# A change to a kernel

A Trainium2 kernel in raw Bass. Each change is traced through the code before it is run; then its result is given, and at the end why.

## The inputs

From the reference program:

~~~python
kernel_name = 'mk_flamingo_gated_d2_seqx_r8_112fb4'
~~~

The reference program's inputs, by name, type and shape:

~~~text
x: float32 [64, 64, 128]
ctx_1024: float32 [64, 64, 128]
g_xattn: float32 [2]
g_ffn: float32 [2]
L0_xattn_wq: float32 [128, 128]
L0_xattn_wk: float32 [128, 128]
L0_xattn_wv: float32 [128, 128]
L0_xattn_wo_w: float32 [128, 128]
L0_xattn_wo_b: float32 [128]
L0_ffn_gate_w: float32 [64, 128]
L0_ffn_gate_bias: float32 [64]
L0_ffn_Wg: float32 [64, 88, 128]
L0_ffn_Wu: float32 [64, 88, 128]
L0_ffn_Wd: float32 [64, 128, 88]
L0_ffn_Sg: float32 [176, 128]
L0_ffn_Su: float32 [176, 128]
L0_ffn_Sd: float32 [128, 176]
L1_xattn_W_q: float32 [128, 128]
L1_xattn_b_q: float32 [128]
L1_xattn_W_k: float32 [128, 128]
L1_xattn_b_k: float32 [128]
L1_xattn_W_v: float32 [128, 128]
L1_xattn_b_v: float32 [128]
L1_xattn_W_o: float32 [128, 128]
L1_xattn_b_o: float32 [128]
L1_ffn_Wg: float32 [128, 8]
L1_ffn_W1: float32 [8, 128, 512]
L1_ffn_b1: float32 [8, 512]
L1_ffn_W2: float32 [8, 512, 128]
L1_ffn_b2: float32 [8, 128]
~~~

## The kernel

This version passes the check below. Parts that the changes do not touch are left out, as marked.

~~~python
import numpy as np
from contextlib import ExitStack
import concourse.bass as bass
from concourse import mybir
ALU = mybir.AluOpType
ACT = mybir.ActivationFunctionType
AX = mybir.AxisListType
F32 = mybir.dt.float32
F32R = mybir.dt.float32r
BF16 = mybir.dt.bfloat16
P = 128
BATCH, SEQ, D = 64, 64, 128
TOK = BATCH * SEQ
# ... lines 14 to 16 left out
GB = 4
GTOK = GB * SEQ
GROUPS = TOK // GTOK
LAGS = 8
# ... lines 21 to 29 left out
CHUNKS = (ROUTED[0] + -(-SHARED // P), ROUTED[1])
CW = (3 * P, 2 * P)
# ... lines 32 to 34 left out
FTOK = 512
FGROUPS = TOK // FTOK
C_ID, C_JM, C_HM, C_COS, C_SIN, C_BAND, C_TRI, C_END = 0, 128, 130, 134, 198, 262, 326, 390
# ... lines 38 to 55 left out
def spread_rows():
    row = np.arange(P)
    sel0 = (row % STRIP_E)[:, None] == (np.arange(STRIP_E * I0) // I0)[None, :]
    sel1 = (np.arange(2 * E1) % E1)[:, None] == (np.arange(E1 * P) // P)[None, :]
    return sel0.astype(np.float32), sel1.astype(np.float32)
def build(nc, A, out):
    x_dram = A["x"].rearrange("b s d -> (b s) d").rearrange("(t p) d -> p t d", p=P)
    out_dram = out.rearrange("b s d -> (b s) d").rearrange("(t p) d -> p t d", p=P)
    with ExitStack() as ctx:
        def sb(name, shape, dt=F32):
            return ctx.enter_context(nc.sbuf_tensor(name, shape, dt))
        def sem(name):
            return ctx.enter_context(nc.semaphore(name))
        bank = [ctx.enter_context(nc.psum_tensor(f"bank{i}", [P, 512], F32)) for i in range(8)]
        score = bank[0:4]
        w0, w1, w2, w3 = bank[4:8]
        x = sb("x", [P, TOK])
        xn2T = sb("xn2T", [P, TOK])
        rwT = sb("rwT", [P, TOK], F32R)
        cst = sb("cst", [P, C_END])
# ... lines 76 to 78 left out
        weights = sb("weights", [P, CHUNKS[0] * CW[0]])
        sel = sb("sel", [P, STRIP_E * I0], F32R)
        sel1 = sel[0:2 * E1, 0:E1 * P]
        gates = sb("gates", [P, 4])
# ... lines 83 to 95 left out
        with nc.sbuf_tensor("arena", [P, 6144], F32) as arena:
            pass
        ctxT = arena[:, 0:1024].rearrange("p (u b c s) -> p u b c s", u=2, b=GB, c=2)
# ... lines 99 to 106 left out
        xnT = arena[:, 1024:1536].rearrange("p (u n) -> p u n", u=2)
        rope = arena[:, 1536:2560].rearrange("p (u n) -> p u n", u=4)
        kr = sb("kr", [P, GTOK])
        km = arena[:, 2560:4608].rearrange("p (u b h s) -> p u b h s", u=2, b=GB, h=4)
        qT = arena[:, 4608:5120].rearrange("p (u n) -> p u n", u=2)
# ... lines 112 to 116 left out
        on = arena[:, 5120:5632].rearrange("p (u t e) -> p u t e", u=2, t=2)
        aT = sb("aT", [P, GTOK])
        xb = sb("xb", [P, 2, GTOK])
# ... lines 120 to 130 left out
        gsum = sb("gsum", [P, 16])
        cmp = sb("cmp", [P, 2, P])
        rank = sb("rank", [P, 16])
        masked = sb("masked", [P, 2 * E0])
        top8 = sb("top8", [P, 2, 8])
        rest = sb("rest", [P, 2 * E0])
        wsel = sb("wsel", [P, 2 * E0])
        wsum = sb("wsum", [P, 2])
        rw = sb("rw", [P, 4 * E0])
        rwr = sb("rwr", [P, 2 * E0], F32R)
        s_const = sem("s_const"); s_x = sem("s_x"); s_ffw = sem("s_ffw"); s_sel = sem("s_sel")
        s_setup = sem("s_setup"); s_half = sem("s_half"); s_ones = sem("s_ones")
        s_out = sem("s_out")
        def layer_semaphores(L):
            names = (
                "weights", "tanh", "prep",
                "stats", "varp", "rstd", "xn", "xt", "xt_copied", "kp", "k_read", "k_roped", "k_masked",
                "qp", "q_read", "q_done", "vp", "v_masked", "v_done",
                "scores", "max_done", "shifted", "probs", "pt", "pt_copied", "op", "rden", "o_done",
                "at", "at_copied", "xb", "y", "resid", "stats2", "varp2", "rstd2", "xn2", "x2t", "x2t_copied",
                "x2_kept", "lg", "lg_read", "route_v", "route_p", "p2v", "v2p", "rt", "rt_copied", "a2v", "v2a", "chain",
                "x_hi", "x_lo", "w_hi", "w_lo", "gate", "up", "spread", "act", "prod", "hid", "h_hi", "h_lo", "down",
                "y_copied", "yt", "x_done")
            S = {name: sem(f"{name}{L}") for name in names}
            S["ctx"] = [sem(f"ctx_loaded{L}_{i}") for i in range(2)]
# ... lines 156 to 158 left out
        layers = [layer_semaphores(0), layer_semaphores(1)]
        block = ctx.enter_context(nc.Block())
        def first(value, n):
            return isinstance(value, int) and value == n
        held = {}
        def hold(eng, semaphore, value):
            eng.wait_ge(semaphore, value)
            if not isinstance(value, int):
                n = held.setdefault((eng.engine, semaphore.name), len(held))
                if eng.engine == mybir.EngineType.Pool:
                    eng.tensor_tensor(idle[:, n:n + 1], mhalf[:, 0:1], mhalf[:, 1:2], ALU.add)
                else:
                    eng.tensor_copy(idle[:, n:n + 1], cst[:, 0:1])
        def slots(eng, step):
            def has_group(j):
                return [0 <= j - lag < GROUPS for lag in range(LAGS)]
            for j in range(LAGS):
                step(j, j % 2, *has_group(j))
            with eng.Fori(0, (GROUPS - LAGS) // 2) as i:
                for h in range(2):
                    step(i * 2 + LAGS + h, h, *has_group(LAGS))
            for j in range(GROUPS, GROUPS + LAGS - 1):
                step(j, j % 2, *has_group(j))
        def pairs(eng, group):
            group(0, 0)
            with eng.Fori(0, (FGROUPS - 2) // 2) as i:
                group(i * 2 + 1, 1)
                group(i * 2 + 2, 0)
            group(FGROUPS - 1, 1)
# ... lines 188 to 198 stand in the diff
                sp.dma_start(wv[:], A[pre + "wv"]).then_inc(S["weights"], 16)
                sp.dma_start(wo[:], A[pre + "wo"]).then_inc(S["weights"], 16)
                r = A[pre + "router"]
                sp.dma_start(wr[:, 0:r.shape[1]], r).then_inc(S["weights"], 16)
                sp.dma_start(brow[:, 0, :], A[pre + "bo"].rearrange("(a n) -> a n", a=1).to_broadcast([P, P])).then_inc(S["weights"], 16)
                if L == 0:
                    sp.dma_start(brow[:, 1, 0:E0], A["L0_ffn_gate_bias"].rearrange("(a n) -> a n", a=1).to_broadcast([P, E0])).then_inc(S["weights"], 16)
                else:
# ... lines 207 to 220 stand in the diff
                sp.dma_start(b2[h * E1:(h + 1) * E1, :], A["L1_ffn_b2"]).then_inc(s_ffw, 16)
# ... lines 222 to 228 stand in the diff
            def attention(L):
                S = layers[L]
                pe.wait_ge(s_setup, 3)
                pe.wait_ge(S["weights"], N_SMALL[L])
                if L:
                    pe.wait_ge(layers[0]["x_done"], FGROUPS)
                def step(j, par, n, f, m, v, b, c, r, k):
                    F, M, V, B, C, K = j - 1, j - 2, j - 3, j - 4, j - 5, j - 7
                    odd = 1 - par
                    def peeled(*js):
                        return isinstance(j, int) and j in js
                    def scores(u, half):
# ... lines 241 to 243 left out
                        if half == 0 and not first(M, 0):
                            pe.wait_ge(S["probs"], M * 4 + (u - 3))
                        rows = slice(32 * u, 32 * u + 32)
                        for bb in range(half * 2, half * 2 + 2):
                            out = score[u][bb % 2 * SEQ:(bb % 2 + 1) * SEQ, half * 256:(half + 1) * 256]
                            mm = pe.matmul(out, qT[rows, par, bb * SEQ:(bb + 1) * SEQ], km[rows, par, bb, :, :],
                                           start=half == 0, stop=False, skip_group_check=True)
                        if L == 0 and half:
                            mm = pe.matmul(score[u][:, :], idb[:], band[:].unsqueeze(1).to_broadcast([P, 8, 64]),
# ... lines 253 to 255 left out
                    def shift(u):
                        pe.wait_ge(S["max_done"], M * 4 + (u + 1))
                        pe.matmul(score[u][:, :], idr[:], nmax[:, u, :].unsqueeze(2).to_broadcast([P, 8, 64]),
# ... lines 259 to 269 left out
                    def values(u):
# ... lines 271 to 274 left out
                        if not (u == 0 and first(V, 0)):
                            pe.wait_ge(S["o_done"], V * 4 + u)
                        for pair in range(4):
                            h = u * 4 + pair % 2 * 2
                            for b2 in range(2):
                                mm = pe.matmul(w[b2 * SEQ:(b2 + 1) * SEQ, pair * 2 * VW:(pair + 1) * 2 * VW],
                                               work2[:, u % 2, pair * P + b2 * SEQ:pair * P + (b2 + 1) * SEQ],
                                               vm[:, odd, pair // 2 * 2 + b2, h:h + 2, :], start=True, stop=True,
                                               skip_group_check=True)
                        mm.then_inc(S["op"], 1)
                    def turn_x():
                        pe.wait_ge(S["xn"], F + 1)
                        if not v and not first(F, 0):
                            pe.wait_ge(S["q_read"], F)
                        for t in range(2):
                            mm = pe.transpose(w0[:, t * P:(t + 1) * P], xn[:, odd, t, :], ident)
                        mm.then_inc(S["xt"], 1)
                    def project(n, w, rhs, done):
                        for h in range(2 - L):
                            mm = pe.matmul(w[:, h * GTOK:(h + 1) * GTOK], wq[:, n, h * P:(h + 1) * P], rhs,
# ... lines 295 to 301 stand in the diff
                        pe.wait_ge(S["k_read"], F + 1)
                        project(0, w0, xnT[:, odd, :], S["qp"])
                    def project_v():
                        if c:
                            pe.wait_ge(S["lg_read"], C + 1)
                        elif b:
                            pe.wait_ge(S["resid"], B + 1)
                        elif not first(F, 0):
                            pe.wait_ge(S["v_masked"], F)
                        for bb in range(GB):
                            mm = pe.matmul(w1[:, bb * P:(bb + 1) * P], ctxT[:, odd, bb, :, :], wv[:], start=True, stop=True)
                        mm.then_inc(S["vp"], 1)
                    def back_attn():
                        pe.wait_ge(S["o_done"], B * 4 + 4)
                        if peeled(GROUPS + 2, GROUPS + 3):
# ... lines 317 to 319 left out
                        for t in range(2):
                            mm = pe.transpose(w1[:, t * P:(t + 1) * P], on[:, par, t, :], ident)
                        mm.then_inc(S["at"], 1)
                    def back_out():
                        pe.wait_ge(S["at_copied"], B + 1)
# ... lines 325 to 327 left out
                    def back_turn():
                        pe.wait_ge(S["xn2"], C + 1)
                        if b:
                            pe.wait_ge(S["resid"], B + 1)
# ... lines 332 to 342 left out
                    def back_weights():
                        E = (E0, E1)[L]
                        pe.wait_ge(S["route_v"], K + 1)
                        if f:
                            pe.wait_ge(S["q_read"], F + 1)
# ... lines 348 to 351 left out
                        mm.then_inc(S["rt"], 1)
# ... lines 353 to 357 left out
                    if v: values(0); turn(1)
# ... lines 359 to 364 left out
                    if v: values(1); turn(2)
# ... lines 366 to 368 left out
                    if v: values(2)
# ... lines 370 to 374 left out
                    if v: values(3)
# ... lines 376 to 379 left out
            def mixture(L):
                S = layers[L]
                chunks, routed, lag = CHUNKS[L], ROUTED[L], DLAG[L]
                pe.wait_ge(s_ffw, (2 * 16, 6 * 16)[L])
                pe.wait_ge(s_sel, 16 * (L + 1))
                pe.wait_ge(S["x2_kept"], GROUPS)
                pe.wait_ge(S["rt_copied"], GROUPS)
                pe.wait_ge(S["x2t_copied"], GROUPS)
                pe.wait_ge(S["o_done"], GROUPS * 4)
# ... lines 389 to 395 left out
                def down(g, c, ring):
                    pe.wait_ge(S["h_lo"], g * chunks + (c + 1))
                    if c == 0:
                        if not first(g, 0):
# ... lines 400 to 406 left out
                def turn_back(g):
                    pe.wait_ge(S["y_copied"], g + 1)
                    if not first(g, 0):
                        pe.wait_ge(S["x_done"], g)
                    for t in range(4):
                        mm = pe.transpose(bank[7][:, t * P:(t + 1) * P], ysb[:, t * P:(t + 1) * P], cst[:, C_ID:C_ID + P])
                    mm.then_inc(S["yt"], 1)
                def group(g, u):
                    k0 = g * chunks
                    x_parts = [xin[:, u, a, :] for a in range(2)]
                    for c in range(chunks):
                        used = not first(g, 0) or c >= 2
# ... lines 419 to 421 left out
                        pe.wait_ge(S["w_lo"], k0 + (c + 1))
                        if used:
                            pe.wait_ge(S["act"], k0 + (c - 1))
                        split_product(bank[c % 2][:, :], parts(slot, 0), x_parts, True, True).then_inc(S["gate"], 1)
                        if L == 0:
                            if used:
                                pe.wait_ge(S["prod"], k0 + (c - 1))
                            split_product(bank[2 + c % 2][:, :], parts(slot, 1), x_parts, True, True).then_inc(S["up"], 1)
                        if c < routed:
                            if used:
                                pe.wait_ge(S["hid"], k0 + (c - 1))
# ... lines 433 to 441 left out
                        elif not first(g, 0):
                            down(g - 1, chunks - lag + c, 1 - u)
                        if c == lag + 1 and not first(g, 0):
                            turn_back(g - 1)
                pairs(pe, group)
                for c in range(chunks - lag, chunks):
                    down(FGROUPS - 1, c, 1)
                turn_back(FGROUPS - 1)
            for L in range(2):
                attention(L)
                mixture(L)
        @block.scalar
        def _(act):
# ... lines 455 to 472 stand in the diff
                    def exps(u):
                        act.wait_ge(S["shifted"], M * 4 + (u + 1))
                        act.activation(work[:, u, :], score[u][:, :], ACT.Exp, scale=scale).then_inc(S["probs"], 1)
                    def keep_weights():
                        act.wait_ge(S["rt"], K + 1)
                        act.activation(rwT[0:2 * E, bass.ds(K * GTOK, GTOK)], w0[0:2 * E, 0:GTOK], ACT.Copy).then_inc(S["rt_copied"], 1)
                    def copy_attn():
                        act.wait_ge(S["at"], B + 1)
                        act.activation(aT[:], w1[:, 0:GTOK], ACT.Copy).then_inc(S["at_copied"], 1)
                    def copy_xn():
                        act.wait_ge(S["xt"], F + 1)
                        act.activation(xnT[:, odd, :], w0[:, 0:GTOK], ACT.Copy).then_inc(S["xt_copied"], 1)
                    def copy_xn2():
# ... lines 486 to 488 left out
                        act.activation(ysb[:, 0:GTOK], w1[:, 0:GTOK], ACT.Copy).then_inc(S["x2t_copied"], 1)
                    def mask_keys():
                        if L == 0:
                            act.wait_ge(S["k_roped"], F + 1)
                        else:
                            act.wait_ge(S["kp"], F + 1)
                            if first(F, 0):
                                act.wait_ge(S["prep"], 1)
                        for h in range(4):
                            if L == 0:
                                a = act.activation(km[:, odd, :, h, :], kr[:].rearrange("p (b s) -> p b s", s=SEQ), ACT.Copy,
                                                   scale=cst[:, C_HM + h:C_HM + h + 1])
                            else:
                                a = act.activation(km[:, odd, :, h, :], w0[:, 0:GTOK].rearrange("p (b s) -> p b s", s=SEQ), ACT.Identity,
                                                   bias=bk4[:, h:h + 1], scale=cst[:, C_HM + h:C_HM + h + 1])
                        a.then_inc(S["k_masked"], 1)
                    def read_logits():
                        if L == 1 and not first(C, 0):
                            act.wait_ge(S["p2v"], C)
                        act.wait_ge(S["lg"], C + 1)
                        if L == 0:
                            act.activation(sg[:], w1[:, 0:2 * E0], ACT.Exp, scale=-1.0).then_inc(S["lg_read"], 1)
                        else:
                            act.activation(sg[:, 0:2 * E1], w1[:, 0:2 * E1], ACT.Copy).then_inc(S["lg_read"], 1)
# ... lines 513 to 519 stand in the diff
                    if m: exps(0)
                    if f: copy_xn()
                    if v: copy_turned(2)
                    if m: exps(1)
                    if f and L == 1: mask_keys()
                    if c: copy_xn2()
                    if v: copy_turned(3)
# ... lines 527 to 536 left out
                last = FGROUPS * chunks
                act.wait_ge(s_ffw, (2 * 16, 6 * 16)[L])
                act.wait_ge(S["x2_kept"], GROUPS)
                act.wait_ge(S["rt_copied"], GROUPS)
                act.wait_ge(S["at"], GROUPS)
                act.wait_ge(S["lg"], GROUPS)
                def split_input(g, u):
                    if not (first(g, 0) or first(g, 1)):
                        act.wait_ge(S["down"], (g - 1) * chunks)
                    act.activation(xin[:, u, 0, :], xn2T[:, bass.ds(g * FTOK, FTOK)], ACT.Copy).then_inc(S["x_hi"], 1)
                    act.activation(xin[0:2 * E, u, 2, :], rwT[0:2 * E, bass.ds(g * FTOK, FTOK)].bitcast(F32), ACT.Copy).then_inc(S["x_hi"], 1)
                def split_weights(n, c, slot):
                    if not (isinstance(n, int) and n < RING[L]):
                        act.wait_ge(S["down"], n - (RING[L] - 1))
                    act.activation(wsplits[L][:, slot % RING[L], 0, 0:CW[L]], weights[:, c * CW[L]:(c + 1) * CW[L]],
                                   ACT.Copy).then_inc(S["w_hi"], 1)
                def split_hidden(n, c):
                    act.wait_ge(S["hid"], n + 1)
                    if not (isinstance(n, int) and n < 2):
                        act.wait_ge(S["down"], n - 1)
                    act.activation(hsplit[:, c % 2, 0, :], work2[:, c % 2, :], ACT.Copy).then_inc(S["h_hi"], 1)
                def copy_sum(g):
                    act.wait_ge(S["down"], (g + 1) * chunks)
                    if not first(g, 0):
                        act.wait_ge(S["yt"], g)
                    act.activation(ysb[:], bank[6][:, :], ACT.Copy).then_inc(S["y_copied"], 1)
                def group(g, u):
                    k0 = g * chunks
                    if first(g, 0):
# ... lines 566 to 568 left out
                    for c in range(chunks):
                        if c + AHEAD[L] < chunks or not first(g, FGROUPS - 1):
                            split_weights(k0 + (c + AHEAD[L]), (c + AHEAD[L]) % chunks, u * chunks + c + AHEAD[L])
                        if c == DLAG[L] and not first(g, 0):
                            copy_sum(g - 1)
                        act.wait_ge(S["gate"], k0 + (c + 1))
                        if not first(g, 0) or c >= 2:
                            act.wait_ge(S["hid" if L else "prod"], k0 + (c - 1))
# ... lines 577 to 581 left out
                        if not first(g, 0) or c >= 1:
                            split_hidden(k0 + (c - 1), c - 1)
                        if c == chunks // 2 and not first(g, FGROUPS - 1):
                            split_input(g + 1, 1 - u)
                pairs(act, group)
                split_hidden(last - 1, chunks - 1)
                copy_sum(FGROUPS - 1)
        @block.vector
        def _(dve):
            dve.wait_ge(s_const, 16)
# ... lines 592 to 604 stand in the diff
                                      brow[:, 1, :].rearrange("p (n t d) -> p n t d", t=2, d=HD),
                                      cst[:, C_JM:C_JM + 2].unsqueeze(1).unsqueeze(3).to_broadcast([P, 8, 2, HD]), ALU.mult)
                dve.tensor_scalar(bk4[:], cst[:, C_HM:C_HM + 4], bcol[:, 1:2] if L else 0.0, None, ALU.mult).then_inc(S["prep"], 1)
                def step(j, par, n, f, m, v, b, c, r, k):
# ... lines 609 to 614 stand in the diff
                        hold(dve, S["stats"], j + 1)
                        for t in range(2):
                            a = dve.bn_aggr(mv[:, par, t, :], st[:, par, t, :])
                        a.then_inc(S["varp"], 1)
                    def norm_apply():
                        dve.wait_ge(S["rstd"], j * 2 + 2)
                        for t in range(2):
                            a = dve.tensor_scalar(xn[:, par, t, :], x[:, bass.ds(j * GTOK + t * P, P)],
                                                  mv[:, par, t, 0:1], rs[:, par, t:t + 1], ALU.subtract, ALU.mult)
                        a.then_inc(S["xn"], 1)
                    def max_rows(u):
                        dve.wait_ge(S["scores"], M * 4 + (u + 1))
                        dve.tensor_reduce(nmax[:, u, :], score[u][:].rearrange("p (a k) -> p a k", k=SEQ), AX.X, ALU.max,
                                          negate=True).then_inc(S["max_done"], 1)
                    def outs(u):
# ... lines 630 to 632 left out
                        dve.reciprocal(rden[:, odd, :, :], o[:, :, :, HD]).then_inc(S["rden"], 1)
                        dve.wait_ge(S["rden"], V * 4 + (u + 1))
                        dve.tensor_tensor(on[:, odd, :, 32 * u:32 * u + 32].rearrange("p t (h d) -> p t h d", d=HD),
                                          o[:, :, :, 0:HD], rden[:, odd, :, :].unsqueeze(3).to_broadcast([P, 2, 4, HD]),
                                          ALU.mult).then_inc(S["o_done"], 1)
                    def rotate(n, w, ready, read):
                        dve.wait_ge(ready, F + 1)
                        if n == 0:
                            if not first(F, 0):
                                dve.wait_ge(S["k_roped"], F)
                        else:
                            if not first(F, 0):
                                dve.wait_ge(S["q_done"], F)
                        for h in range(2):
                            a = dve.tensor_tensor(rope[:, 2 * n + h, :].rearrange("p (b s) -> p b s", s=SEQ),
                                                  w[:, h * GTOK:(h + 1) * GTOK].rearrange("p (b s) -> p b s", s=SEQ),
                                                  cst[:, C_COS + 64 * h:C_COS + 64 * h + 64].unsqueeze(1).to_broadcast([P, GB, 64]),
                                                  ALU.mult)
                        a.then_inc(read, 1)
                    def mask_values():
                        dve.wait_ge(S["vp"], F + 1)
                        dve.tensor_tensor(vm[:, odd, :, :, 0:HD].rearrange("p b (n t) d -> p (b n) t d", t=2),
                                          w1[:].rearrange("p (n t d) -> p n t d", t=2, d=HD),
                                          cst[:, C_JM:C_JM + 2].unsqueeze(1).unsqueeze(3).to_broadcast([P, GB * 8, 2, HD]),
                                          ALU.mult).then_inc(S["v_masked"], 1)
                    def residual():
                        dve.wait_ge(S["y"], B + 1)
                        dve.wait_ge(S["xb"], B + 1)
                        xs = x[:, bass.ds(B * GTOK, GTOK)]
                        dve.scalar_tensor_tensor(xs, w1[:, 0:GTOK], gates[:, L:L + 1], xb[:, par, :], ALU.mult, ALU.add).then_inc(S["resid"], 1)
                        hold(dve, S["resid"], B + 1)
                        for t in range(2):
                            a = dve.bn_stats(st2[:, t, :], x[:, bass.ds(B * GTOK + t * P, P)])
                        a.then_inc(S["stats2"], 1)
                        hold(dve, S["stats2"], B + 1)
                        for t in range(2):
                            a = dve.bn_aggr(mv2[:, par, t, :], st2[:, t, :])
                        a.then_inc(S["varp2"], 1)
                    def norm2_apply():
                        dve.wait_ge(S["rstd2"], C * 2 + 2)
                        for t in range(2):
                            a = dve.tensor_scalar(xn2[:, t, :], x[:, bass.ds(C * GTOK + t * P, P)],
                                                  mv2[:, odd, t, 0:1], rs2[:, odd, t:t + 1], ALU.subtract, ALU.mult)
# ... lines 676 to 682 left out
                    def score_three():
                        dve.wait_ge(S["v2a"], C * 3 + 2)
                        dve.tensor_tensor(choice[:].rearrange("p (t e) -> p t e", e=E0), sc[:].rearrange("p (t e) -> p t e", e=E0),
                                          brow[:, 1, 0:E0].unsqueeze(1).to_broadcast([P, 2, E0]), ALU.add).then_inc(S["v2a"], 1)
                    def score_four():
                        hold(dve, S["v2a"], C * 3 + 3)
# ... lines 689 to 691 left out
                    def score_logits():
# ... lines 693 to 696 left out
                        dve.tensor_tensor(choice[:, 0:2 * E1].rearrange("p (t e) -> p t e", e=E1), lg,
                                          top8[:, 0, 0:2].unsqueeze(2).to_broadcast([P, 2, E1]), ALU.subtract).then_inc(S["v2a"], 1)
# ... lines 699 to 712 left out
                    def pick_three():
                        dve.wait_ge(S["chain"], R * links + 2)
                        dve.scalar_tensor_tensor(ws, rest[:], MASKED * 0.5, sc[:], ALU.is_lt, ALU.mult).then_inc(S["chain"], 1)
                    def pick_best_two():
                        dve.wait_ge(S["a2v"], R + 1)
                        dve.wait_ge(S["p2v"], R + 1)
                        dve.tensor_tensor(ws, sc[:, 0:2 * E], masked[:, 0:2 * E], ALU.mult).then_inc(S["chain"], 1)
# ... lines 720 to 729 left out
                    def weigh_four():
                        hold(dve, S["chain"], R * links + links - 2)
                        dve.scalar_tensor_tensor(wt, wt, (RSCALE, 1.0)[L], wsum[:].unsqueeze(2).to_broadcast([P, 2, E]),
                                                 ALU.mult, ALU.mult).then_inc(S["chain"], 1)
# ... lines 734 to 736 left out
                    def weigh_six():
# ... lines 738 to 740 left out
                        if not first(R, 0):
                            dve.wait_ge(S["rt"], R)
                        dve.tensor_copy(parts[:, :, 0, :], kept.bitcast(F32).rearrange("p (t e) -> p t e", e=strip))
                        dve.tensor_tensor(parts[:, :, 1, :], ws.rearrange("p (t e) -> p t e", e=strip),
                                          kept.bitcast(F32).rearrange("p (t e) -> p t e", e=strip),
                                          ALU.subtract).then_inc(S["route_v"], 1)
                    def bias_queries():
                        dve.wait_ge(S["qp"], F + 1)
                        dve.tensor_scalar(qT[:, odd, :], w0[:, 0:GTOK], bcol[:, 0:1], None, ALU.add).then_inc(S["q_done"], 1)
# ... lines 750 to 782 left out
                dve.wait_ge(S["pt_copied"], GROUPS * 4)
                def split_input(g, u):
                    dve.wait_ge(S["x_hi"], g * 2 + 2)
                    dve.tensor_tensor(xin[:, u, 1, :], xn2T[:, bass.ds(g * FTOK, FTOK)], xin[:, u, 0, :].bitcast(F32),
                                      ALU.subtract).then_inc(S["x_lo"], 1)
                def split_hidden(n, c):
                    dve.wait_ge(S["h_hi"], n + 1)
                    dve.tensor_tensor(hsplit[:, c % 2, 1, :], work2[:, c % 2, :], hsplit[:, c % 2, 0, :].bitcast(F32),
                                      ALU.subtract).then_inc(S["h_lo"], 1)
                def add_sum(g):
                    dve.wait_ge(S["yt"], g + 1)
                    xs = x[:, bass.ds(g * FTOK, FTOK)]
                    dve.scalar_tensor_tensor(xs, bank[7][:, :], gates[:, 2 + L:3 + L], xs, ALU.mult, ALU.add).then_inc(S["x_done"], 1)
                def group(g, u):
                    k0 = g * chunks
                    if first(g, 0):
# ... lines 799 to 812 stand in the diff
                            dve.wait_ge(S["spread"], g * routed + (c + 1))
                            dve.tensor_tensor(held, work[:, (2 + c % 2, c % 2)[L], :], bank[4 + c % 2][:, :],
# ... lines 815 to 821 stand in the diff
                        if c == chunks // 2 and not first(g, FGROUPS - 1):
                            split_input(g + 1, 1 - u)
                pairs(dve, group)
                split_hidden(FGROUPS * chunks - 1, chunks - 1)
                add_sum(FGROUPS - 1)
                dve.wait_ge(S["x_done"], FGROUPS)
        @block.gpsimd
        def _(pool):
            pool.memset(mhalf[:], -0.5).then_inc(s_half, 1)
            pool.dma_start(sel[:], A["sel0"]).then_inc(s_sel, 16)
            pool.wait_ge(s_half, 1)
# ... lines 833 to 840 stand in the diff
                    def add_bias():
                        if not (first(V, 0) or first(V, 1)):
                            pool.wait_ge(S["resid"], V - 1)
                        pool.tensor_tensor(xb[:, odd, :].rearrange("p (t d) -> p t d", d=P),
                                           x[:, bass.ds(V * GTOK, GTOK)].rearrange("p (t d) -> p t d", d=P),
                                           gbo[:].unsqueeze(1).to_broadcast([P, 2, P]), ALU.add).then_inc(S["xb"], 1)
                    def deviation(varp, rstd, group, var, plus, inverse):
                        hold(pool, varp, group + 1)
# ... lines 849 to 851 left out
                    def rope_keys():
                        pool.wait_ge(S["k_read"], F + 1)
                        if not first(F, 0):
                            pool.wait_ge(S["k_masked"], F)
                        pool.tensor_tensor(kr[:], rope[:, 0, :], rope[:, 1, :], ALU.add).then_inc(S["k_roped"], 1)
                    def rope_queries():
                        pool.wait_ge(S["q_read"], F + 1)
                        pool.tensor_tensor(qT[:, odd, :], rope[:, 2, :], rope[:, 3, :], ALU.add).then_inc(S["q_done"], 1)
                    def bias_values():
                        pool.wait_ge(S["v_masked"], F + 1)
                        vals = vm[:, odd, :, :, 0:HD]
                        pool.tensor_tensor(vals, vals, bvm[:].rearrange("p (h d) -> p h d", d=HD).unsqueeze(1).to_broadcast([P, GB, HEADS, HD]),
                                           ALU.add).then_inc(S["v_done"], 1)
                    if r and L == 0:
                        pool.wait_ge(S["v2p"], R + 1)
                        route0(R)
                    if r and L == 1:
                        pool.wait_ge(S["lg_read"], R + 1)
                        route1(R)
                    if b: deviation(S["varp2"], S["rstd2"], B, mv2[:, par, :, 1], ve2[:, par, :], rs2[:, par, :])
# ... lines 872 to 888 stand in the diff
                    c = cmp[:, 1, 0:64].rearrange("p (i j) -> p i j", j=4)
                    link(pool.tensor_tensor(cmp[:, 0, 0:32].rearrange("p (i j) -> p i j", j=2), c[:, :, 0:2], c[:, :, 2:4], ALU.add))
                    c = cmp[:, 0, 0:32].rearrange("p (i j) -> p i j", j=2)
                    link(pool.tensor_tensor(rank[:], c[:, :, 0], c[:, :, 1], ALU.add))
                def route0(B):
                    n = [0]
# ... lines 895 to 901 stand in the diff
                    if not first(B, 0):
# ... lines 903 to 920 stand in the diff
                    for c in range(chunks):
                        slot = (u * chunks + c) % RING[L]
                        pool.wait_ge(S["w_hi"], g * chunks + (c + 1))
                        pool.tensor_tensor(wsplits[L][:, slot, 1, 0:CW[L]], weights[:, c * CW[L]:(c + 1) * CW[L]],
                                           wsplits[L][:, slot, 0, 0:CW[L]].bitcast(F32), ALU.subtract).then_inc(S["w_lo"], 1)
                pairs(pool, group)
def kernel(**inputs):
    import concourse.bacc as _bacc
    from concourse.bass_utils import run_bass_kernel_spmd as _run
    I = {k: np.asarray(v) for k, v in inputs.items()}
# ... lines 931 to 937 stand in the diff
        w = I["L0_xattn_w" + s].T
        a["L0_w" + s] = np.concatenate([w, w[:, swap]], axis=1)
        a["L1_w" + s] = I["L1_xattn_W_" + s]
    a["L0_wv"], a["L1_wv"] = I["L0_xattn_wv"].T, I["L1_xattn_W_v"]
    a["L0_wo"], a["L1_wo"] = I["L0_xattn_wo_w"].T, I["L1_xattn_W_o"]
    a["L0_bo"], a["L1_bo"] = I["L0_xattn_wo_b"], I["L1_xattn_b_o"]
    a["L1_bq"], a["L1_bk"], a["L1_bv"] = I["L1_xattn_b_q"], I["L1_xattn_b_k"], I["L1_xattn_b_v"]
    a["L0_router"], a["L1_router"] = I["L0_ffn_gate_w"].T, I["L1_ffn_Wg"]
    rows = CHUNKS[0] * P
    gate, up, down = np.zeros((3, rows, D), np.float32)
    gate[:ROUTED0], up[:ROUTED0] = I["L0_ffn_Wg"].reshape(ROUTED0, D), I["L0_ffn_Wu"].reshape(ROUTED0, D)
    gate[ROUTED0:ROUTED0 + SHARED], up[ROUTED0:ROUTED0 + SHARED] = I["L0_ffn_Sg"], I["L0_ffn_Su"]
    down[:ROUTED0] = I["L0_ffn_Wd"].transpose(0, 2, 1).reshape(ROUTED0, D)
    down[ROUTED0:ROUTED0 + SHARED] = I["L0_ffn_Sd"].T
    turned = [w.reshape(CHUNKS[0], P, D).transpose(2, 0, 1) for w in (gate, up)]
    a["mix0"] = np.concatenate(turned + [down.reshape(CHUNKS[0], P, D).transpose(1, 0, 2)], axis=2).reshape(P, -1)
    w1 = I["L1_ffn_W1"].transpose(1, 0, 2).reshape(D, CHUNKS[1], P)
    w2 = I["L1_ffn_W2"].reshape(CHUNKS[1], P, D).transpose(1, 0, 2)
    a["mix1"] = np.concatenate([w1, w2], axis=2).reshape(P, -1)
    a["b1"] = I["L1_ffn_b1"].reshape(CHUNKS[1], P).T
    nc = _bacc.Bacc("TRN2", target_bir_lowering=False, num_devices=1)
    arrays, args = {}, {}
    for name, v in a.items():
        v = np.ascontiguousarray(v)
        arrays[f"in_{name}"] = v
        args[name] = nc.dram_tensor(f"in_{name}", v.shape, mybir.dt.from_np(v.dtype), kind="ExternalInput").ap()
    out = nc.dram_tensor("out_0", (BATCH, SEQ, D), F32, kind="ExternalOutput").ap()
# ... lines 965 to 967 left out
~~~

## The check

Each version is built for the chip and then run in the instruction-level simulator with its race detector on. The run must end, and the outputs must be finite and agree with the reference within bounds. A version can fail by a data race, a semaphore race, a deadlock, NaN or inf, wrong values, a read of memory that it has not written, or a refusal by the build. The simulator fills memory that was never written with NaN and refuses most reads of bytes that still belong to an earlier tile.

## Change 1, to the kernel above

~~~diff
--- before.py
+++ after.py
@@ -188,11 +188,11 @@
         @block.sync
         def _(sp):
             sp.dma_start(cst[:], A["cst"]).then_inc(s_const, 16)
-            S = layers[0]
             def small(L, S):
                 pre = f"L{L}_"
-                sp.dma_start(gates[:, 0:2], A["g_xattn"].rearrange("(a n) -> a n", a=1).to_broadcast([P, 2])).then_inc(S["weights"], 16)
-                sp.dma_start(gates[:, 2:4], A["g_ffn"].rearrange("(a n) -> a n", a=1).to_broadcast([P, 2])).then_inc(S["weights"], 16)
+                if L == 0:
+                    sp.dma_start(gates[:, 0:2], A["g_xattn"].rearrange("(a n) -> a n", a=1).to_broadcast([P, 2])).then_inc(S["weights"], 16)
+                    sp.dma_start(gates[:, 2:4], A["g_ffn"].rearrange("(a n) -> a n", a=1).to_broadcast([P, 2])).then_inc(S["weights"], 16)
                 for n, s in enumerate(("q", "k")):
                     src = A[pre + "w" + s]
                     sp.dma_start(wq[:, n, 0:src.shape[1]], src).then_inc(S["weights"], 16)
@@ -207,14 +207,21 @@
                     sp.dma_start(brow[:, 1, :], A["L1_bv"].rearrange("(a n) -> a n", a=1).to_broadcast([P, P])).then_inc(S["weights"], 16)
                     sp.dma_start(bcol[:, 0:1], A["L1_bq"].rearrange("(n a) -> n a", a=1)).then_inc(S["weights"], 16)
                     sp.dma_start(bcol[:, 1:2], A["L1_bk"].rearrange("(n a) -> n a", a=1)).then_inc(S["weights"], 16)
+            def load_x(first_part, last_part):
+                tiles = TOK // P // 4
+                for t in range(first_part * tiles, last_part * tiles, tiles):
+                    sp.dma_start(x[:, t * P:(t + tiles) * P].rearrange("p (t d) -> p t d", d=P),
+                                 x_dram[:, t:t + tiles, :]).then_inc(s_x, 16)
+            load_x(0, 1)
             small(0, layers[0])
-            for t in range(0, 32, 8):
-                sp.dma_start(x[:, t * P:(t + 8) * P].rearrange("p (t d) -> p t d", d=P), x_dram[:, t:t + 8, :]).then_inc(s_x, 16)
+            load_x(1, 4)
             for part in range(2):
                 cols = slice(part * CHUNKS[0] // 2 * CW[0], (part + 1) * CHUNKS[0] // 2 * CW[0])
                 sp.dma_start(weights[:, cols], A["mix0"][:, cols]).then_inc(s_ffw, 16)
+            sp.wait_ge(layers[0]["rt"], GROUPS)
+            sp.wait_ge(layers[0]["route_v"], GROUPS)
+            small(1, layers[1])
             sp.wait_ge(layers[0]["x_done"], FGROUPS)
-            small(1, layers[1])
             sp.dma_start(weights[:, 0:CHUNKS[1] * CW[1]], A["mix1"]).then_inc(s_ffw, 16)
             sp.dma_start(b1[:], A["b1"]).then_inc(s_ffw, 16)
             for h in range(2):
@@ -222,7 +229,7 @@
             sp.wait_ge(layers[1]["x_done"], FGROUPS)
             sp.dma_start(out_dram, x[:].rearrange("p (t d) -> p t d", d=P)).then_inc(s_out, 16)
             sp.wait_ge(s_out, 16)
-        N_SMALL = [9 * 16, 11 * 16]
+        N_SMALL = [9 * 16, 9 * 16]
         @block.tensor
         def _(pe):
             ident = cst[:, C_ID:C_ID + P]
@@ -295,7 +302,7 @@
                                            start=True, stop=True)
                         mm.then_inc(done, 1)
                     def project_k():
-                        pe.wait_ge(S["ctx"][odd], (F - odd) * 16 + 32)
+                        pe.wait_ge(S["ctx"][odd], (F - odd) * 8 + 16)
                         pe.wait_ge(S["xt_copied"], F + 1)
                         project(1, w0, ctxT[:, odd, :, 0, :], S["kp"])
                     def project_q():
@@ -455,18 +462,19 @@
             for L in range(2):
                 S = layers[L]
                 E = (E0, E1)[L]
-                act.wait_ge(S["weights"], N_SMALL[L])
-                act.activation(gates[:], gates[:], ACT.Tanh).then_inc(S["tanh"], 1)
+                def load_context(j, par):
+                    act.dma_start(arena[:, par * 2 * GTOK:(par + 1) * 2 * GTOK],
+                                  A["ctxT"][:, bass.ds(j * 2 * GTOK, 2 * GTOK)]).then_inc(S["ctx"][par], 16)
+                if L:
+                    act.wait_ge(layers[0]["x_done"], FGROUPS)
+                load_context(0, 0)
+                if L == 0:
+                    act.wait_ge(S["weights"], N_SMALL[L])
+                    act.activation(gates[:], gates[:], ACT.Tanh).then_inc(S["tanh"], 1)
                 scale = (HD ** 0.5, HD ** -0.5)[L]
                 def step(j, par, n, f, m, v, b, c, r, k):
                     F, M, V, B, C, K = j - 1, j - 2, j - 3, j - 4, j - 5, j - 7
                     odd = 1 - par
-                    def load_context():
-                        if not (first(j, 0) or first(j, 1)):
-                            act.wait_ge(S["vp"], j - 1)
-                        src = A["ctxT"][:, bass.ds(j * GTOK, GTOK)].rearrange("d (b s) -> d b s", s=SEQ)
-                        for u in range(2):
-                            act.dma_start(ctxT[:, par, :, u, :], src).then_inc(S["ctx"][par], 16)
                     def copy_turned(u):
                         act.wait_ge(S["pt"], V * 4 + (u + 1))
                         act.activation(work2[:, u % 2, :], (w0, w3, w3, w3)[u][:, :], ACT.Copy).then_inc(S["pt_copied"], 1)
@@ -513,7 +521,10 @@
                     def keep_xn2():
                         act.wait_ge(S["x2t_copied"], C + 1)
                         act.activation(xn2T[:, bass.ds(C * GTOK, GTOK)], ysb[:, 0:GTOK], ACT.Copy).then_inc(S["x2_kept"], 1)
-                    if n: load_context()
+                    if n and not first(j, 0):
+                        if not first(j, 1):
+                            act.wait_ge(S["vp"], j - 1)
+                        load_context(j, par)
                     if v: copy_turned(0)
                     if b: copy_attn()
                     if v: copy_turned(1)
@@ -592,13 +603,15 @@
             dve.tensor_copy(idr[:], cst[:, C_ID:C_ID + P]).then_inc(s_setup, 1)
             dve.tensor_copy(idb[:], cst[:, C_ID:C_ID + P]).then_inc(s_setup, 1)
             dve.tensor_copy(band[:], cst[:, C_BAND:C_BAND + 64]).then_inc(s_setup, 1)
-            dve.wait_ge(s_x, 64)
             dve.tensor_copy(vm[:].rearrange("p a b h x -> p (a b h) x")[:, :, HD].rearrange("p (n t) -> p n t", t=2),
                             cst[:, C_JM:C_JM + 2].unsqueeze(1).to_broadcast([P, GB * HEADS, 2])).then_inc(s_ones, 1)
             for L in range(2):
                 S = layers[L]
                 E = (E0, E1)[L]
-                dve.wait_ge(S["tanh"], 1)
+                if L == 0:
+                    dve.wait_ge(S["tanh"], 1)
+                else:
+                    dve.wait_ge(S["weights"], N_SMALL[L])
                 dve.tensor_scalar(gbo[:], brow[:, 0, :], gates[:, L:L + 1], None, ALU.mult)
                 if L:
                     dve.tensor_tensor(bvm[:].rearrange("p (n t d) -> p n t d", t=2, d=HD),
@@ -609,6 +622,10 @@
                     F, M, V, B, C, R = j - 1, j - 2, j - 3, j - 4, j - 5, j - 6
                     odd = 1 - par
                     def norm_stats():
+                        if L == 0 and (first(j, 0) or first(j, 4)):
+                            dve.wait_ge(s_x, (j // 4 + 1) * 16)
+                        if L == 0 and first(j, LAGS - 1):
+                            dve.wait_ge(s_x, 64)
                         for t in range(2):
                             a = dve.bn_stats(st[:, par, t, :], x[:, bass.ds(j * GTOK + t * P, P)])
                         a.then_inc(S["stats"], 1)
@@ -799,14 +816,15 @@
                         split_input(g, u)
                     for c in range(chunks):
                         held = work2[:, c % 2, :]
+                        used_before = not first(g, 0) or c >= 1
                         if L == 0:
                             dve.wait_ge(S["act"], k0 + (c + 1))
                             dve.wait_ge(S["up"], k0 + (c + 1))
                             dve.tensor_tensor(work[:, 2 + c % 2, :], work[:, c % 2, :], bank[2 + c % 2][:, :],
                                               ALU.mult).then_inc(S["prod"], 1)
-                            dve.wait_ge(S["prod"], k0 + (c + 1))
-                        else:
-                            dve.wait_ge(S["act"], k0 + (c + 1))
+                        if L == 0 and used_before:
+                            split_hidden(k0 + (c - 1), c - 1)
+                        dve.wait_ge(S["act" if L else "prod"], k0 + (c + 1))
                         if not first(g, 0) or c >= 2:
                             dve.wait_ge(S["h_lo"], k0 + (c - 1))
                         if c < routed:
@@ -815,7 +833,7 @@
                                               ALU.mult).then_inc(S["hid"], 1)
                         else:
                             dve.tensor_copy(held, work[:, 2 + c % 2, :]).then_inc(S["hid"], 1)
-                        if not first(g, 0) or c >= 1:
+                        if L and used_before:
                             split_hidden(k0 + (c - 1), c - 1)
                         if c == 5 and not first(g, 0):
                             add_sum(g - 1)
@@ -833,8 +851,6 @@
             for L in range(2):
                 S = layers[L]
                 pool.wait_ge(S["prep"], 1)
-                if L:
-                    pool.dma_start(sel1, A["sel1"]).then_inc(s_sel, 16)
                 def step(j, par, n, f, m, v, b, c, r, k):
                     F, V, B, R = j - 1, j - 3, j - 4, j - 6
                     odd = 1 - par
@@ -872,17 +888,19 @@
                     if f and L == 0: rope_keys(); rope_queries()
                     if n: deviation(S["varp"], S["rstd"], j, mv[:, par, :, 1], ve[:, par, :], rs[:, par, :])
                     if v: add_bias()
+                    if L and first(j, LAGS - 1):
+                        pool.dma_start(sel1, A["sel1"]).then_inc(s_sel, 16)
                     if f and L == 1: bias_values()
                 def ranks(link, val):
-                    for t in range(2):
-                        vj = val[:, t * 8:t * 8 + 8].unsqueeze(1).to_broadcast([P, 8, 8])
-                        vi = val[:, t * 8:t * 8 + 8].unsqueeze(2).to_broadcast([P, 8, 8])
-                        gt = cmp[:, 0, t * 64:t * 64 + 64].rearrange("p (i j) -> p i j", j=8)
-                        eq = cmp[:, 1, t * 64:t * 64 + 64].rearrange("p (i j) -> p i j", j=8)
-                        link(pool.tensor_tensor(gt, vj, vi, ALU.subtract))
-                        link(pool.tensor_scalar(eq, gt, 0.0, None, ALU.is_equal))
-                        link(pool.tensor_scalar(gt, gt, 0.0, None, ALU.is_gt))
-                        link(pool.tensor_tensor(eq, eq, cst[:, C_TRI:C_END].rearrange("p (i j) -> p i j", j=8), ALU.mult))
+                    values = val[:, 0:16].rearrange("p (t e) -> p t e", t=2)
+                    vj = values.unsqueeze(2).to_broadcast([P, 2, 8, 8])
+                    vi = values.unsqueeze(3).to_broadcast([P, 2, 8, 8])
+                    gt, eq = cmp[:, 0, :], cmp[:, 1, :]
+                    link(pool.tensor_tensor(gt.rearrange("p (t i j) -> p t i j", i=8, j=8), vj, vi, ALU.subtract))
+                    link(pool.tensor_scalar(eq, gt, 0.0, None, ALU.is_equal))
+                    link(pool.tensor_scalar(gt, gt, 0.0, None, ALU.is_gt))
+                    eq2 = eq.rearrange("p (t n) -> p t n", t=2)
+                    link(pool.tensor_tensor(eq2, eq2, cst[:, C_TRI:C_END].unsqueeze(1).to_broadcast([P, 2, 64]), ALU.mult))
                     link(pool.tensor_tensor(cmp[:, 0, :], cmp[:, 0, :], cmp[:, 1, :], ALU.add))
                     c = cmp[:, 0, :].rearrange("p (i j) -> p i j", j=8)
                     link(pool.tensor_tensor(cmp[:, 1, 0:64].rearrange("p (i j) -> p i j", j=4), c[:, :, 0:4], c[:, :, 4:8], ALU.add))
@@ -895,7 +913,7 @@
                     def link(ins):
                         n[0] += 1
                         ins.then_inc(S["route_p"], 1)
-                        hold(pool, S["route_p"], B * 14 + n[0])
+                        hold(pool, S["route_p"], B * 10 + n[0])
                     link(pool.tensor_tensor(gsum[:], gtop[:, :, 0], gtop[:, :, 1], ALU.add))
                     ranks(link, gsum)
                     link(pool.tensor_scalar(rank[:], rank[:], float(TOPG0), None, ALU.is_lt))
@@ -903,18 +921,18 @@
                         pool.wait_ge(S["route_v"], B)
                     pool.tensor_tensor(masked[:].rearrange("p (g e) -> p g e", e=8), choice[:].rearrange("p (g e) -> p g e", e=8),
                                        rank[:].unsqueeze(2).to_broadcast([P, 16, 8]), ALU.mult).then_inc(S["p2v"], 1)
-                    assert n[0] == 14, n[0]
+                    assert n[0] == 10, n[0]
                 def route1(B):
                     n = [0]
                     def link(ins):
                         n[0] += 1
                         ins.then_inc(S["route_p"], 1)
-                        hold(pool, S["route_p"], B * 12 + n[0])
+                        hold(pool, S["route_p"], B * 8 + n[0])
                     ranks(link, sg)
                     if not first(B, 0):
                         hold(pool, S["route_v"], B)
                     pool.tensor_scalar(masked[:, 0:16], rank[:], 2.0, None, ALU.is_lt).then_inc(S["p2v"], 1)
-                    assert n[0] == 12, n[0]
+                    assert n[0] == 8, n[0]
                 slots(pool, step)
                 chunks = CHUNKS[L]
                 def group(g, u):
@@ -931,7 +949,7 @@
     swap = np.concatenate([np.arange(64, 128), np.arange(0, 64)])
     a = {"cst": constants(), "x": I["x"]}
     a["sel0"], a["sel1"] = spread_rows()
-    a["ctxT"] = I["ctx_1024"].reshape(TOK, D).T
+    a["ctxT"] = np.repeat(I["ctx_1024"].transpose(2, 0, 1)[:, :, None], 2, axis=2).reshape(D, 2 * TOK)
     for n in ("g_xattn", "g_ffn", "L0_ffn_gate_bias", "L1_ffn_b2"):
         a[n] = I[n]
     for s in "qk":
~~~

### Trace

1. Inventory.
- sync: `gates` loads only for L == 0. `load_x(0, 1)`, `small(0)`, `load_x(1, 4)` replace one x loop. `small(1)` moves ahead of the `x_done` wait, behind `rt` and `route_v`. `N_SMALL[1]` becomes 144.
- tensor: the `ctx` wait becomes `(F - odd) * 8 + 16`.
- scalar: one context DMA per group from a duplicated `ctxT`; group 0 hoisted; Tanh only in layer 0.
- vector: `s_x` 64 wait replaced by waits in `norm_stats`; layer 1 waits `weights`; `split_hidden` moves earlier for L == 0.
- gpsimd: `sel1` load moves to j = 7; `ranks` fused; counts 14/12 become 10/8.
- host: `np.repeat` of the context.

2. Count of `weights`. Layer 0: gates 2, wq 2, wv, wo, router, bo, gate bias = 9, so 144. Layer 1: wq 2, wv, wo, router, bo, bv, bq, bk = 9, so 144. Each wait asks for the full total, so no partial count is used.

3. Does early `small(1)` overwrite weights still in use? The sync queue waits `rt` 16 and `route_v` 16. The last `rt` comes from `back_weights` with K = 15 at j = 22, the last attention slot. PE matmuls complete in program order, so earlier reads of wq, wv, wo and wr are over. DVE's `score_three` reads `brow[:, 1, 0:E0]` for C = 15 at j = 20, and `route_v` 16 follows at R = 15, j = 21. Its `brow[:, 0, :]` read is in the layer-0 prologue. Allocation lines of wq and the rest are left out; whether they share bytes with mixture buffers cannot be read here.

4. What did layer 1's `weights` wait formerly imply? It stood behind layer 0's `x_done`. Now ACT has an explicit `act.wait_ge(layers[0]["x_done"], FGROUPS)`, PE already has one, and DVE ended layer 0 with its own `x_done` wait. Pool waits `prep` 1 of layer 1, raised by DVE after that. The arena load for layer 1 is therefore behind the last `down`, `yt` and `add_sum`. `gates` keeps its tanh values, written once and ordered by `tanh` on DVE.

5. Context layout. Source after `transpose(2, 0, 1)[:, :, None]` and repeat is [128, 64, 2, 64], flattened as batch, copy, s. The arena half is 512 columns as b = 4, c = 2, s = 64. Column start is j * 512, so group 15 ends at 8192 = 2 * TOK. Values: F = 0 waits `ctx[0]` 16; F = 1 waits `ctx[1]` 16; F = 2 waits 32; F = 3 waits (2) * 8 + 16 = 32; F = 15 waits 14 * 8 + 16 = 128, eight loads. The load for j = 2 waits `vp` 1, so group 0's load has landed and been consumed before another increment of that parity. At most one load per `ctx` semaphore is in flight.

6. `ranks`. `values` is [P, 2, 8]; `unsqueeze(2)` varies over j, `unsqueeze(3)` over i, giving [P, 2, 8, 8], the former two 64-wide halves. The triangle is broadcast over t. Links: subtract, equal, greater, mult, add, and three folding adds = 8. `route0` adds the gsum sum and the final is_lt: 10. Both asserts agree, and `hold` uses B * 10 and B * 8. Each in-place link waits for its predecessor. All operands are SBUF, legal for Pool.

7. `sel1` at j = 7. The first loop runs j = 0 to 7 with ints, so `first(j, LAGS - 1)` fires once. The old bytes of `sel` were last read by PE in mixture(0), before `x_done`, before layer 1 `prep`. PE waits `s_sel` 32 before mixture(1).

8. Can the moved `split_hidden` deadlock? DVE at c = 1, g = 0: prod 2, then waits `h_hi` 1. ACT at c = 1 reads after `gate` 2, acts, then `split_hidden(0)` waits `hid` 1, raised by DVE at c = 0. At c = 6, DVE needs `h_hi` 6; ACT needs `hid` 6 (present) and `down` 4. That down reads `h_lo` 4, present. PE at iteration 6 itself needs `act` 5, `prod` 5, `hid` 5, all present. At g = 1, c = 0 the call serves chunk k0 - 1, and ACT's iteration 0 serves the same chunk before its `copy_sum` at c = DLAG. DLAG's value is left out; for lags up to four the counts stand. Reuse of work2 is behind `h_lo` k0 + (c - 1), already raised by the moved call. No cycle appears.

9. Now the x loads. TOK // P // 4 = 8 tiles, so each part covers 1024 columns, groups 0-3, 4-7, 8-11, 12-15. All four DMAs do `.then_inc(s_x, 16)` and nothing on the sync queue waits between them: part 0, nine small loads, parts 1, 2, 3 are all issued while earlier ones may be in flight. DVE at j = 0 waits `s_x` 16 and reads `x[:, 0:256]`; at j = 4 it waits 32; at j = 7 it waits 64, before the dynamic loop reads groups 8 on.

10. Does `s_x >= 16` mean that part 0 landed? One issuing queue might seem to order them. The Trainium skill's DMA page says that completion is not FIFO per issuing engine, since the SDMA engines finish independently, each adding 1. It warns that two DMAs in flight on one semaphore let a wait pass on the later one's early completions. Example: part 0 has 15 engines done, part 1 has one engine done: the sum is 16 while eight partitions of part 0 are stale. The 32 wait has the same hole with parts 2 and 3.

11. Does another wait close this? `norm_stats` at j = 0 follows `tanh`, which follows `weights` 144. Those are other DMAs, issued before parts 1 to 3; they do not order the completion of parts 1 to 3, so the 32 wait stays open. `s_const` predates x. The wait for 64 is the sum of all four and is sound, but it comes at j = 7, after groups 0 to 6 were read. The removed `dve.wait_ge(s_x, 64)` was the line that made this total. Elsewhere shared DMA semaphores are waited at the sum of everything then in flight: `weights` 144, `s_ffw` 32 then 96 and `s_sel` 16 then 32, each with `x_done` between, and `ctx` split by parity. The `s_x` 16 and 32 waits are the only partial ones.

12. Other x readers: Pool's `add_bias` of V = 0 at j = 3 follows DVE's stats through `varp`, so it inherits the same assumption and adds no new path.

13. Weighing: the `ctx`, ranks, weights and mixture changes trace as sound. The exposed point is DVE's `s_x` 16 at j = 0, met first, then 32 at j = 4. Values would probably still be right in simulated timing, since part 0 is issued well ahead; the forecast fault is that different increments can meet the wait, a semaphore race. The doubt is whether the detector treats DMAs of one queue as completing in order; if it does, the version passes.

Verdict before the run: it fails with a semaphore race (chance of passing: 42 in 100).

### Result

The version failed with a semaphore race.

~~~text
SemaphoreRace: DVE (I-11323) waits for semaphore $101 s_x >= 32, which can be met by SP (I-63) (incremented it to 32) and also by SP (I-65) (incremented it to 64): on hardware the wait may pass after either.
~~~

## Trying a fix

Step 10 found it: DVE's `s_x >= 32` is the j = 4 wait; SP's I-63, reaching 32, is part 1, and I-65, reaching 64, part 3. Ordering parts 2 and 3 behind 32, and part 1 behind 16, mends the partial wait that the message names without new semaphores.

~~~diff
--- before.py
+++ after.py
@@ -215,5 +215,8 @@
             load_x(0, 1)
             small(0, layers[0])
-            load_x(1, 4)
+            sp.wait_ge(s_x, 16)
+            load_x(1, 2)
+            sp.wait_ge(s_x, 32)
+            load_x(2, 4)
             for part in range(2):
                 cols = slice(part * CHUNKS[0] // 2 * CW[0], (part + 1) * CHUNKS[0] // 2 * CW[0])
~~~

Part 1 is issued only after part 0 has raised `s_x` to 16, and parts 2 and 3 only after 32, so each later increment follows those a wait counted. DVE's 64 stays the full total. SP waits only on its own issued loads, so no cycle arises. The remaining risk is a hidden fault, chiefly the early `small(1)` meeting buffers whose allocations are left out. Chance of passing: 85 in 100.

The patched version passed the check.

The pass confirms that the two added waits close the reported race: each increment that an early wait does not count now follows those that it counts; nothing was run on a chip. The patch adds more order than needed: the x parts and the `mix0` loads lose overlap that a semaphore per part would keep. "SP waits only on its own issued loads" fits those two waits; SP also waits `rt`, `route_v` and `x_done`.

## Why change 1 failed

The deciding rule is the one from the Trainium skill's DMA page in step 10. An uncounted increment is harmless if it is ordered after the wait or after the increments counted, and issue on one queue gives neither. The old `dve.wait_ge(s_x, 64)` was safe because 64 is the sum of all four increments. A chip could be harmed: the page records stale partitions on trn2 from this sharing. No run here shows stale `x` in this kernel.

The trace in hindsight. The forecast of a semaphore race was right, and steps 9 to 11 decided it. Step 13 says "DVE's `s_x` 16 at j = 0, met first"; the message names the wait at j = 4. It does not name the 16 wait, which DVE had passed before. Step 13's doubt "whether the detector treats DMAs of one queue as completing in order" is settled: it does not for this pair. Step 3 (allocations), step 7 (the last reads of `sel`) and step 8 (the value of `DLAG`) rested on left-out lines; the patched version's pass keeps those changes, in the check only.

To carry over. When one wait for the total of several DMAs is split into earlier partial waits, check that every later DMA on the same semaphore is issued after the wait, or after the DMAs that the wait counts have completed; otherwise give each part its own semaphore, or issue the later DMA behind a wait for the earlier ones.
